# A change to a kernel

A Trainium2 kernel in Tile for eight cores. Each change is traced through the code before it is run; then its result is given, and at the end why.

## The inputs

From the reference program:

~~~python
kernel_name = 'mk_seq_preln_d1_jaxref_r8_dd3721'
_drawn_inputs = setup_float32
def setup_float32(seed: int=0):
    np.random.seed(seed)
    _w = jnp.asarray
    def _L0_attn_setup():
        import jax, jax.numpy as jnp
        import numpy as np
        B, L, D_IN, D_OUT, H, WIN = (1, 256, 128, 128, 16, 64)
        D_H = D_OUT // H
        key = jax.random.key(0)
        ks = jax.random.split(key, 5)
        s = 0.02
        return {'x': jax.random.normal(ks[0], (B, L, D_IN), dtype=jnp.float32), 'Wq': jax.random.normal(ks[1], (D_IN, D_OUT), dtype=jnp.float32) * s, 'Wk': jax.random.normal(ks[2], (D_IN, D_OUT), dtype=jnp.float32) * s, 'Wv': jax.random.normal(ks[3], (D_IN, D_OUT), dtype=jnp.float32) * s, 'Wo': jax.random.normal(ks[4], (D_OUT, D_IN), dtype=jnp.float32) * s}
    _L0_attn_in = _L0_attn_setup()
    def _L0_ffn_setup():
        import jax, jax.numpy as jnp
        import numpy as np
        TOP_K = 2
        CAPACITY_FACTOR = 1.0
        key = jax.random.key(0)
        ks = jax.random.split(key, 4)
        sl, bs, hs, ffn, E = (256, 8, 128, 512, 8)
        x = jax.random.normal(ks[0], (sl, bs, hs), dtype=jnp.float32)
        w_router = jax.random.normal(ks[1], (hs, E), dtype=jnp.float32) * 0.02
        w1 = jax.random.normal(ks[2], (E, hs, ffn), dtype=jnp.float32) * 0.02
        w2 = jax.random.normal(ks[3], (E, ffn, hs), dtype=jnp.float32) * 0.02
        bias = jnp.zeros((1, 1, hs), dtype=jnp.float32)
        return {'x': x, 'w_router': w_router, 'w1': w1, 'w2': w2, 'bias': bias}
    _L0_ffn_in = _L0_ffn_setup()
    _d = {'L0_attn_x': _L0_attn_in['x'], 'L0_attn_Wq': _L0_attn_in['Wq'], 'L0_attn_Wk': _L0_attn_in['Wk'], 'L0_attn_Wv': _L0_attn_in['Wv'], 'L0_attn_Wo': _L0_attn_in['Wo'], 'L0_ffn_w_router': _L0_ffn_in['w_router'], 'L0_ffn_w1': _L0_ffn_in['w1'], 'L0_ffn_w2': _L0_ffn_in['w2'], 'L0_ffn_bias': _L0_ffn_in['bias']}
    _x0 = _d['L0_attn_x']
    _d['L0_attn_x'] = jax.random.normal(jax.random.fold_in(jax.random.key(0), 1), (8, 1024, 128), dtype=_x0.dtype)
    del _x0
    return _d
def setup_float32(seed=0):
    import zlib
    import numpy as np
    out = dict(_drawn_inputs(seed))
    spreads = {'L0_ffn_bias': (0.0, 0.1)}
    factors = {'L0_attn_Wq': 8.0,
     'L0_attn_Wk': 8.0,
     'L0_attn_Wv': 8.0,
     'L0_attn_Wo': 7.971,
     'L0_ffn_w_router': 5.303,
     'L0_ffn_w1': 4.756,
     'L0_ffn_w2': 4.689}
    for name, (base, spread) in spreads.items():
        noise = np.random.default_rng([zlib.crc32(name.encode()), seed]).standard_normal(out[name].shape)
        drawn = base * np.exp(spread * noise) if base else spread * noise
        out[name] = jnp.asarray(drawn.astype(out[name].dtype))
    for name, factor in factors.items():
        out[name] = (out[name] * factor).astype(out[name].dtype)
    return out
def setup_inputs():
    return {k: jnp.asarray(v).astype(jnp.bfloat16) for k, v in setup_float32(0).items()}
~~~

## The kernel

This version passes the check below.

~~~python
import ml_dtypes
import numpy as np
import concourse.bass as bass
from concourse import mybir
F32 = mybir.dt.float32
BF16 = mybir.dt.bfloat16
F16 = mybir.dt.float16
ALU = mybir.AluOpType
AF = mybir.ActivationFunctionType
AX = mybir.AxisListType
CORES = ("core_a", "core_b", "hbm")
SSCALE = 2.0**-16
def input_shard_spec():
    return {"L0_attn_x": (CORES, None, None)}
def _consts():
    p = np.arange(128)
    s = p // 32
    i = p % 32
    ident = np.eye(128)
    selT = (i[:, None] == i[None, :]).astype(np.float32)
    c = np.arange(96)
    age = c[None, :] - i[:, None]
    tri = np.where((age >= 0) & (age < 64), 0.0, -30000.0)
    tri4 = np.tile(tri, (1, 4))
    hm = np.repeat(((p // 8) % 4)[:, None] == np.arange(4)[None, :], 32, axis=1)
    vm = np.repeat(s[:, None] == np.arange(4)[None, :], 8, axis=1)
    ca = np.concatenate([ident, selT, tri4, hm, vm], 1).astype(np.float16)
    iota = np.tile((1000 + np.tile(np.arange(64), 8))[None, :], (128, 1))
    lstrict = (p[:, None] < p[None, :]).astype(np.float32)
    cb = np.concatenate([lstrict, iota], 1).astype(np.float16)
    tb = np.tile(-1e-6 * np.arange(8), (128, 2))
    cf = tb.astype(np.float32)
    sones = (((np.arange(32) // 8)[None, :] == s[:, None]) * SSCALE).astype(ml_dtypes.bfloat16)
    lt = np.repeat((np.arange(8)[None, :] < np.arange(8)[:, None]), 8, axis=1)
    return ca, cb, cf, sones, lt.astype(np.float32)
def kernel(tc, ins, outs):
    nc = tc.nc
    x, out = ins["L0_attn_x"], outs[0]
    pid = nc.sync.partition_id()
    ca_d, cb_d, cf_d, so_d, lt_d = [nc.inline_tensor(a, name=f"cst{k}") for k, a in enumerate(_consts())]
    Q = range(4)
    with (
        tc.tile_pool(name="w", bufs=1) as wp,
        tc.tile_pool(name="act", bufs=1) as ap,
        tc.tile_pool(name="tmp", bufs=2) as tp,
        tc.tile_pool(name="psb", bufs=2, space=bass.MemoryType.PSUM) as pb,
        tc.tile_pool(name="psa", bufs=2, space=bass.MemoryType.PSUM) as pa,
        tc.tile_pool(name="pss", bufs=2, space=bass.MemoryType.PSUM) as pss,
    ):
        big = lambda: pb.tile([128, 2, 512], F32, name="big")
        accb = lambda: pa.tile([128, 512], F32, name="accb")
        sm = lambda: pss.tile([128, 512], F32, name="sm")
        sm16 = lambda: pss.tile([128, 1024], F16, name="sm16", tag="sm")
        xv = x[0].rearrange("(q p c) d -> p q c d", q=4, c=2)
        xs = [ap.tile([128, 2, 128], BF16, name=f"xs{q}") for q in Q]
        ca = wp.tile([128, 800], F16, name="ca")
        cf = wp.tile([128, 16], F32, name="cf")
        cb = wp.tile([128, 640], F16, name="cb")
        sones = wp.tile([128, 32], BF16, name="sones")
        wqkv = [wp.tile([128, 128], BF16, name=f"wqkv{k}") for k in range(4)]
        wr = wp.tile([128, 8], BF16, name="wr")
        bias = wp.tile([128, 128], BF16, name="bias")
        lt = wp.tile([128, 64], F32, name="lt")
        w1 = wp.tile([128, 8, 512], BF16, name="w1")
        w2 = wp.tile([128, 8, 4, 128], BF16, name="w2")
        nc.sync.dma_start(out=xs[0][:], in_=xv[:, 0])
        nc.scalar.dma_start(out=ca[:, 0:128], in_=ca_d[:, 0:128])
        nc.sync.dma_start(out=xs[1][:], in_=xv[:, 1])
        nc.scalar.dma_start(out=wqkv[0][:], in_=ins["L0_attn_Wq"][:, :])
        nc.sync.dma_start(out=wqkv[1][:], in_=ins["L0_attn_Wk"][:, :])
        nc.scalar.preload_act_table_set("natural_log_exp_and_others")
        nc.sync.dma_start(out=wqkv[2][:], in_=ins["L0_attn_Wv"][:, :])
        nc.sync.dma_start(out=ca[:, 128:800], in_=ca_d[:, 128:800])
        nc.sync.dma_start(out=xs[2][:], in_=xv[:, 2])
        nc.sync.dma_start(out=xs[3][:], in_=xv[:, 3])
        nc.sync.dma_start(out=sones[:], in_=so_d[:, :])
        nc.sync.dma_start(out=wqkv[3][:], in_=ins["L0_attn_Wo"][:, :])
        nc.sync.dma_start(out=wr[:], in_=ins["L0_ffn_w_router"][:, :])
        nc.sync.dma_start(out=cf[:], in_=cf_d[:, :])
        nc.sync.dma_start(out=cb[:], in_=cb_d[:, :])
        nc.sync.dma_start(out=bias[:], in_=ins["L0_ffn_bias"][0].broadcast_to([128, 128]))
        nc.sync.dma_start(out=lt[:], in_=lt_d[bass.ds(pid, 1), :].broadcast_to([128, 64]))
        for e2 in range(2):
            es = slice(4 * e2, 4 * e2 + 4)
            nc.sync.dma_start(out=w1[:, es], in_=ins["L0_ffn_w1"][es].rearrange("e h f -> h e f"))
        for e2 in range(2):
            es = slice(4 * e2, 4 * e2 + 4)
            nc.sync.dma_start(out=w2[:, es], in_=ins["L0_ffn_w2"][es].rearrange("e (f c) h -> f e c h", c=4))
        ident, selT, tri4 = ca[:, 0:128], ca[:, 128:256], ca[:, 256:640]
        hm = ca[:, 640:768].rearrange("p (s i) -> p s i", s=4)
        vm = ca[:, 768:800].rearrange("p (s d) -> p s d", s=4)
        lstrict, iota = cb[:, 0:128], cb[:, 128:640]
        ones = wp.tile([128, 128], F16, name="ones")
        mhalf = wp.tile([128, 2], F32, name="mhalf")
        nc.gpsimd.memset(mhalf[:], -0.5)
        eps = wp.tile([128, 1], F32, name="eps")
        nc.vector.memset(eps[:], 1e-5)
        nc.vector.memset(ones[:], 1.0)
        def bn(src):
            st = tp.tile([128, 2, 6], F32, name="st", bufs=4)
            mv = tp.tile([128, 2, 2], F32, name="mv", bufs=8)
            for c in range(2):
                nc.vector.bn_stats(out=st[:, c], in_=src[:, c])
            for c in range(2):
                nc.vector.bn_aggr(out=mv[:, c], in_=st[:, c])
            return mv
        def rstd_act(mv):
            r = tp.tile([128, 2], F32, name="rstd", bufs=8)
            nc.scalar.activation(r[:], mv[:, :, 1], AF.Ln, bias=eps[:])
            nc.scalar.activation(r[:], r[:], AF.Exp, scale=-0.5)
            return r
        def rstd_pool(mv):
            r = tp.tile([128, 2], F32, name="rstd", bufs=8)
            nc.gpsimd.tensor_scalar(out=r[:], in0=mv[:, :, 1], scalar1=1e-5, scalar2=None, op0=ALU.add)
            nc.gpsimd.tensor_tensor(out=r[:], in0=r[:], in1=mhalf[:], op=ALU.pow)
            return r
        def normalize(src, dst, mv, r):
            for c in range(2):
                nc.vector.tensor_scalar(
                    out=dst[:, c], in0=src[:, c], scalar1=mv[:, c, 0:1], scalar2=r[:, c : c + 1],
                    op0=ALU.subtract, op1=ALU.mult,
                )
        qT = [ap.tile([128, 320], F16, name=f"qT{q}") for q in Q]
        kx = [ap.tile([128, 8, 4, 32], F16, name=f"kx{q}") for q in Q]
        vx = [ap.tile([128, 8, 4, 4, 8], F16, name=f"vx{q}") for q in Q]
        kT = [ap.tile([128, 256], F16, name=f"kT{q}") for q in Q]
        vc = [ap.tile([128, 8, 4, 8], F16, name=f"vc{q}") for q in Q]
        xnT = [ap.tile([128, 256], F16, name=f"xnT{q}") for q in Q]
        nc.gpsimd.memset(qT[3][:, 256:320], 0.0)
        S = {}
        def h_bn(q):
            S["mv", q] = bn(xs[q])
            S["r", q] = rstd_act(S["mv", q])
        def h_norm(q):
            xn = tp.tile([128, 2, 128], F16, name="xn", bufs=3)
            normalize(xs[q], xn, S["mv", q], S["r", q])
            ps = sm16()
            for c in range(2):
                nc.tensor.transpose(ps[:, c * 128 : (c + 1) * 128], xn[:, c], ident)
            S["hps", q] = ps
        def h_qk(q):
            nc.vector.tensor_copy(
                out=xnT[q][:].rearrange("p (t c) -> p c t", c=2),
                in_=S["hps", q][:, 0:256].rearrange("p (c t) -> p c t", c=2),
            )
            ps = sm()
            nc.tensor.matmul(ps[:, 0:256], wqkv[0][:], xnT[q][:], start=True, stop=True)
            nc.tensor.matmul(ps[:, 256:512], wqkv[1][:], xnT[q][:], start=True, stop=True)
            nc.scalar.copy(kT[q][:], ps[:, 256:512])
            nc.scalar.copy(qT[q][:, 0:256], ps[:, 0:256])
            if q:
                nc.gpsimd.tensor_copy(out=qT[q - 1][:, 256:320], in_=qT[q][:, 0:64])
        def h_kx(q):
            nc.vector.tensor_tensor(
                out=kx[q][:],
                in0=kT[q][:].rearrange("p (b i) -> p b i", i=32).unsqueeze(2).broadcast_to([128, 8, 4, 32]),
                in1=hm.unsqueeze(1).broadcast_to([128, 8, 4, 32]), op=ALU.mult,
            )
        def h_v(q):
            ps = sm()
            for b in range(8):
                for s in range(4):
                    nc.tensor.matmul(
                        ps[32 * s : 32 * s + 32, 32 * b : 32 * b + 32], xnT[q][:, 32 * b : 32 * b + 32],
                        wqkv[2][:].rearrange("p (g s d) -> p g s d", g=4, s=4)[:, :, s], start=True, stop=True,
                    )
            nc.scalar.copy(vc[q][:].rearrange("p b g d -> p (b g d)"), ps[:, 0:256])
        def h_vx(q):
            sh = [128, 32, 4, 8]
            nc.vector.tensor_tensor(
                out=vx[q][:].rearrange("p b g s d -> p (b g) s d"),
                in0=vc[q][:].rearrange("p b g d -> p (b g) d").unsqueeze(2).broadcast_to(sh),
                in1=vm.unsqueeze(1).broadcast_to(sh), op=ALU.mult,
            )
        acc = [None] * 4
        first = [0] * 4
        tri2 = tri4.rearrange("p (j k c) -> p j k c", j=4, k=3)[:, :, 0:3:2]
        quads = [slice(32 * g, 32 * g + 32) for g in range(4)]
        def sc(G):
            q, u = divmod(G, 2)
            ps = [big(), big()]
            for g in range(4):
                nc.tensor.matmul(
                    ps[g // 2][:, g % 2, 0:384].rearrange("p (j k c) -> p j k c", j=4, k=3)[:, :, 0:3:2],
                    selT[quads[g]], tri2[quads[g]], start=True, stop=False, skip_group_check=True,
                )
            for j in range(4):
                b = 4 * u + j
                for g in range(4):
                    nc.tensor.matmul(
                        ps[g // 2][:, g % 2, j * 96 : (j + 1) * 96], kx[q][quads[g], b].rearrange("p s i -> p (s i)"),
                        qT[q][quads[g], b * 32 : b * 32 + 96], start=False, stop=True, skip_group_check=True,
                    )
            Ps = []
            for gp in range(2):
                P = tp.tile([128, 2, 384], BF16, name="P", bufs=6)
                nc.scalar.activation(P[:], ps[gp][:, :, 0:384], AF.Exp, scale=8.0**-0.5)
                Ps.append(P)
            S["P", G] = Ps
        def pv(G):
            q, u = divmod(G, 2)
            Ps = S["P", G]
            if G == 0:
                acc[0] = accb()
            if u == 1 and q < 3:
                acc[q + 1] = accb()
            for j in range(4):
                b = 4 * u + j
                gb = 8 * q + b
                for qq in (q, q + 1):
                    lo, hi = max(32 * gb, 256 * qq), min(32 * gb + 96, 256 * qq + 256)
                    if lo >= hi or qq > 3:
                        continue
                    for k in range(2):
                        for g in range(4):
                            lhsT = vx[q][:, b, g].rearrange("p s d -> p (s d)") if k == 0 else sones[:]
                            oo = k * 256 - 256 * qq
                            nc.tensor.matmul(
                                acc[qq][quads[g], lo + oo : hi + oo], lhsT,
                                Ps[g // 2][:, g % 2, j * 96 + lo - 32 * gb : j * 96 + hi - 32 * gb],
                                start=(first[qq] < 4), stop=False, skip_group_check=True,
                            )
                            first[qq] += 1
        x2 = [ap.tile([128, 2, 128], F32, name=f"x2{q}") for q in Q]
        xf = [ap.tile([128, 2, 128], F16, name=f"xf{q}") for q in Q]
        sel = ap.tile([128, 4, 2, 8], F16, name="sel")
        lg = ap.tile([128, 4, 2, 8], F32, name="lg")
        m8 = ap.tile([128, 4, 2, 8], F32, name="m8")
        OH = [ap.tile([128, 2, 8, 64], F16, name=f"OH{q}") for q in Q]
        def p_ctx(q):
            ls = tp.tile([128, 256], F32, name="ls")
            nc.scalar.activation(ls[:], acc[q][:, 256:512], AF.Ln)
            nc.scalar.activation(ls[:], ls[:], AF.Exp, scale=-1.0)
            ctx = ap.tile([128, 256], F16, name=f"ctx{q}")
            nc.vector.scalar_tensor_tensor(
                out=ctx[:], in0=acc[q][:, 0:256], scalar=SSCALE, in1=ls[:], op0=ALU.mult, op1=ALU.mult
            )
            S["ctx", q] = ctx
        def p_res(q):
            ps = sm()
            S["pps", q] = ps
            for c in range(2):
                nc.tensor.matmul(
                    ps[:, c * 128 : c * 128 + 128], S["ctx", q][:].rearrange("p (t c) -> p c t", c=2)[:, c], wqkv[3][:],
                    start=True, stop=True,
                )
            nc.vector.tensor_tensor(
                out=x2[q][:], in0=ps[:, 0:256].rearrange("p (c d) -> p c d", c=2), in1=xs[q][:], op=ALU.add
            )
            S["mv2", q] = bn(x2[q])
            S["r2", q] = rstd_pool(S["mv2", q])
        def p_norm(q):
            normalize(x2[q], xf[q], S["mv2", q], S["r2", q])
            nc.gpsimd.tensor_tensor(
                out=x2[q][:], in0=x2[q][:], in1=bias[:].unsqueeze(1).broadcast_to([128, 2, 128]), op=ALU.add
            )
            xt_ps = S["pps", q][:, 256:384].bitcast(F16)
            for c in range(2):
                nc.tensor.transpose(xt_ps[:, c * 128 : (c + 1) * 128], xf[q][:, c], ident)
        def p_rt(q):
            ps = S["pps", q]
            xfT = tp.tile([128, 256], F16, name="xfT")
            nc.vector.tensor_copy(out=xfT[:], in_=ps[:, 256:384].bitcast(F16))
            for c in range(2):
                nc.tensor.matmul(
                    ps[:, 384 + c * 8 : 392 + c * 8], xfT[:, c * 128 : (c + 1) * 128], wr[:], start=True, stop=True
                )
            nc.vector.tensor_tensor(
                out=lg[:, q], in0=ps[:, 384:400].rearrange("p (c e) -> p c e", c=2),
                in1=cf[:].rearrange("p (c e) -> p c e", c=2), op=ALU.add,
            )
            for c in range(2):
                nc.vector.max(out=m8[:, q, c], in_=lg[:, q, c])
            nc.vector.tensor_tensor(
                out=sel[:, q], in0=lg[:, q], in1=m8[:, q, :, 1:2].broadcast_to([128, 2, 8]), op=ALU.is_ge
            )
            nc.tensor.matmul(
                ps[:, 448:464], lstrict, sel[:, q].rearrange("p c e -> p (c e)"), start=True, stop=True
            )
        def p_qv(q):
            ps = S["pps", q]
            qv = tp.tile([128, 2, 8], F16, name="qv", bufs=4)
            S["qv", q] = qv
            nc.vector.scalar_tensor_tensor(
                out=qv[:], in0=sel[:, q], scalar=1000.0, in1=ps[:, 448:464].rearrange("p (c e) -> p c e", c=2),
                op0=ALU.mult, op1=ALU.add,
            )
        def p_oh(q):
            qv = S["qv", q]
            nc.vector.tensor_tensor(
                out=OH[q][:], in0=qv[:].unsqueeze(3).broadcast_to([128, 2, 8, 64]),
                in1=iota.rearrange("p (e j) -> p e j", e=8).unsqueeze(1).broadcast_to([128, 2, 8, 64]), op=ALU.is_equal,
            )
        W16 = ap.tile([128, 4, 2, 8], F16, name="W16")
        ct = ap.tile([128, 8], F32, name="ct")
        cts = ap.tile([128, 8, 8], F32, name="cts")
        rks = ap.tile([128, 64], F32, name="rks")
        ex = ap.tile([128, 8, 8], F32, name="rex")
        def r_send(cc, recv):
            sh = [128, 4, 2, 8]
            cps = sm()
            nc.tensor.matmul(cps[:, 0:64], ones[:], sel[:].rearrange("p q c e -> p (q c e)"), start=True, stop=True)
            nc.vector.tensor_reduce(
                out=ct[:], in_=cps[:, 0:64].rearrange("p (a e) -> p e a", e=8), axis=AX.X, op=ALU.add
            )
            S["inc"] = cc.remote_dma_broadcast_einops(cts[:], ct[:], remote_sem=recv, repeat="R p f -> S p R f")
            rps = sm()
            rv = rps[:, 0:64].rearrange("p (q c e) -> p q c e", q=4, c=2)
            for c in range(2):
                nc.tensor.matmul(
                    rv, lstrict, sel[:, :, c : c + 1].broadcast_to(sh), start=(c == 0), stop=False, skip_group_check=True
                )
            nc.tensor.matmul(rv[:, :, 1], ident, sel[:, :, 0], start=False, stop=False, skip_group_check=True)
            for q in range(3):
                for c in range(2):
                    nc.tensor.matmul(
                        rps[:, 16 * (q + 1) : 64], ones[:],
                        sel[:, q, c : c + 1].broadcast_to([128, 2 * (3 - q), 8]),
                        start=False, stop=False, skip_group_check=True,
                    )
            nc.vector.tensor_copy(out=rks[:], in_=rps[:, 0:64])
        def r_soft():
            l3 = lg[:].rearrange("p q c e -> p (q c) e")
            m3 = m8[:].rearrange("p q c e -> p (q c) e")
            d = tp.tile([128, 8, 8], F32, name="rd")
            nc.vector.tensor_tensor(out=d[:], in0=l3, in1=m3[:, :, 0:1].broadcast_to([128, 8, 8]), op=ALU.subtract)
            t = tp.tile([128, 8, 8], F32, name="rt")
            tanh = nc.scalar.activation(t[:], d[:], AF.Tanh, scale=0.5)
            nc.vector.tensor_scalar(out=d[:], in0=t[:], scalar1=-1.0, scalar2=1.0, op0=ALU.mult, op1=ALU.add)
            nc.vector.reciprocal(out=d[:], in_=d[:])
            nc.vector.scalar_tensor_tensor(out=ex[:], in0=t[:], scalar=1.0, in1=d[:], op0=ALU.add, op1=ALU.mult)
            se = tp.tile([128, 8], F32, name="se")
            nc.vector.tensor_reduce(out=se[:], in_=ex[:], axis=AX.X, op=ALU.add)
            nc.vector.reciprocal(out=se[:], in_=se[:])
            s3 = sel[:].rearrange("p q c e -> p (q c) e")
            nc.vector.tensor_tensor(out=ex[:], in0=ex[:], in1=se[:].unsqueeze(2).broadcast_to([128, 8, 8]), op=ALU.mult)
            nc.vector.tensor_tensor(out=ex[:], in0=ex[:], in1=s3, op=ALU.mult)
        def r_valid(cc, recv):
            cc.wait_inc(recv, S["inc"], acquire=[cts[:]])
            cm = tp.tile([128, 8, 8], F32, name="cm")
            nc.vector.tensor_tensor(out=cm[:], in0=cts[:], in1=lt[:].rearrange("p (a b) -> p a b", a=8), op=ALU.mult)
            base = tp.tile([128, 8], F32, name="base")
            nc.vector.tensor_reduce(out=base[:], in_=cm[:].rearrange("p r e -> p e r"), axis=AX.X, op=ALU.add)
            rk = tp.tile([128, 8, 8], F32, name="rk")
            nc.vector.tensor_tensor(
                out=rk[:], in0=rks[:].rearrange("p (a e) -> p a e", e=8),
                in1=base[:].unsqueeze(1).broadcast_to([128, 8, 8]), op=ALU.add,
            )
            nc.vector.scalar_tensor_tensor(
                out=W16[:].rearrange("p q c e -> p (q c) e"), in0=rk[:], scalar=2047.5, in1=ex[:],
                op0=ALU.is_lt, op1=ALU.mult,
            )
        mine = [ap.tile([128, 256], BF16, name=f"mine{q}") for q in Q]
        every = [ap.tile([128, 8, 256], BF16, name=f"every{q}") for q in Q]
        def f_gather(q):
            xg = tp.tile([128, 8, 2, 64], F16, name="xg")
            S["xg", q] = xg
            ps = big()
            for c in range(2):
                nc.tensor.matmul(
                    ps[:, c], xf[q][:, c], OH[q][:, c].rearrange("p e j -> p (e j)"), start=True, stop=True
                )
            nc.scalar.copy(xg[:].rearrange("p e c j -> p c e j"), ps[:].rearrange("p c (e j) -> p c e j", e=8))
        def f_up(q, e2):
            ps = big()
            for ee in range(2):
                e = 2 * e2 + ee
                for f in range(4):
                    nc.tensor.matmul(
                        ps[:, ee, f * 128 : f * 128 + 128], w1[:, e].rearrange("p (f c) -> p c f", c=4)[:, f],
                        S["xg", q][:, e].rearrange("p c j -> p (c j)"), start=True, stop=True,
                    )
            h = tp.tile([128, 2, 4, 128], BF16, name="hT", bufs=10)
            nc.scalar.activation(h[:].rearrange("p a f s -> p a (f s)"), ps[:], AF.Gelu_apprx_tanh)
            S["h", q, e2] = h
        def f_oht(q):
            tps = sm16()
            for e in range(8):
                for c in range(2):
                    nc.tensor.transpose(tps[64 * c : 64 * c + 64, 128 * e : 128 * e + 128], OH[q][:, c, e], ident)
            OHT = tp.tile([128, 8, 128], F16, name="OHT")
            nc.vector.tensor_copy(out=OHT[:].rearrange("p e t -> p (e t)"), in_=tps[:])
            S["OHT", q] = OHT
            S["ys", q] = tp.tile([128, 8, 128], F16, name="ys")
        def f_ws(q):
            ps = sm()
            for e in range(8):
                for c in range(2):
                    nc.tensor.matmul(
                        ps[64 * c : 64 * c + 64, e : e + 1], OH[q][:, c, e], W16[:, q, c, e : e + 1],
                        start=True, stop=True,
                    )
            ws = tp.tile([128, 8], F32, name="ws")
            nc.vector.tensor_copy(out=ws[:], in_=ps[:, 0:8])
            S["ws", q] = ws
        def f_down(q, e2):
            if e2 % 2 == 0:
                S["y", q] = accb()
            yv = S["y", q][:].rearrange("p (e d) -> p e d", e=4)
            for ee in range(2):
                e = 2 * e2 + ee
                for f in range(4):
                    nc.tensor.matmul(
                        yv[:, e % 4], S["h", q, e2][:, ee, f], w2[:, e, f], start=(f == 0), stop=(f == 3)
                    )
        def f_ys(q, e4):
            yv = S["y", q][:].rearrange("p (e d) -> p e d", e=4)
            nc.vector.tensor_tensor(
                out=S["ys", q][:, 4 * e4 : 4 * e4 + 4], in0=yv,
                in1=S["ws", q][:, 4 * e4 : 4 * e4 + 4].unsqueeze(2).broadcast_to([128, 4, 128]), op=ALU.mult,
            )
        def f_comb(q):
            ops = big()
            for e in range(8):
                for c in range(2):
                    nc.tensor.matmul(
                        ops[:, c, 0:128], S["OHT", q][64 * c : 64 * c + 64, e], S["ys", q][64 * c : 64 * c + 64, e],
                        start=(e == 0), stop=(e == 7),
                    )
            nc.vector.tensor_tensor(
                out=mine[q][:].rearrange("p (c d) -> p c d", c=2), in0=ops[:, :, 0:128], in1=x2[q][:], op=ALU.add
            )
        def ship(q, cc, sem):
            inc = cc.remote_dma_broadcast_einops(every[q][:], mine[q][:], remote_sem=sem, repeat="R p f -> S p R f")
            cc.wait_inc(sem, inc, acquire=[every[q][:]])
            nc.sync.dma_start(
                out=out[:, 256 * q : 256 * q + 256, :].rearrange("r (p c) d -> p r (c d)", c=2), in_=every[q][:]
            )
        ET = mybir.EngineType
        with tc.collective(
            replica_groups=[list(range(8))], shared_outs=[cts[:]] + [e[:] for e in every], sems=5
        ) as cc, tc.manual_schedule(engines={ET.PE, ET.Activation, ET.DVE}):
            h_bn(0)
            h_bn(1)
            h_norm(0)
            h_qk(0)
            h_norm(1)
            h_kx(0)
            h_v(0)
            h_qk(1)
            sc(0)
            h_vx(0)
            h_kx(1)
            h_v(1)
            h_bn(2)
            h_bn(3)
            h_norm(2)
            sc(1)
            pv(0)
            h_vx(1)
            h_qk(2)
            sc(2)
            pv(1)
            h_kx(2)
            h_v(2)
            h_norm(3)
            p_ctx(0)
            sc(3)
            pv(2)
            h_vx(2)
            h_qk(3)
            p_res(0)
            sc(4)
            pv(3)
            h_kx(3)
            h_v(3)
            p_ctx(1)
            p_norm(0)
            sc(5)
            pv(4)
            h_vx(3)
            p_rt(0)
            p_res(1)
            sc(6)
            pv(5)
            p_ctx(2)
            p_qv(0)
            p_oh(0)
            p_norm(1)
            sc(7)
            pv(6)
            p_res(2)
            p_rt(1)
            f_gather(0)
            pv(7)
            p_ctx(3)
            nc.scalar.preload_act_table_set("gelu_apprx_tanh_and_others")
            p_qv(1)
            p_oh(1)
            p_norm(2)
            p_res(3)
            f_up(0, 0)
            p_rt(2)
            f_up(0, 1)
            p_norm(3)
            p_qv(2)
            f_up(0, 2)
            p_rt(3)
            p_qv(3)
            r_send(cc, cc.sems[0])
            f_up(0, 3)
            f_gather(1)
            r_soft()
            f_oht(0)
            p_oh(2)
            p_oh(3)
            for e2 in range(4):
                f_up(1, e2)
                if e2 == 1:
                    f_down(0, 0)
                    f_down(0, 1)
            f_gather(2)
            r_valid(cc, cc.sems[0])
            for q in Q:
                f_ws(q)
                f_ys(q, 0)
                if q < 2:
                    f_up(q + 2, 0)
                f_down(q, 2)
                if q < 2:
                    f_up(q + 2, 1)
                f_down(q, 3)
                f_ys(q, 1)
                if q < 3:
                    f_oht(q + 1)
                if q < 2:
                    f_up(q + 2, 2)
                if q < 3:
                    f_down(q + 1, 0)
                if q < 2:
                    f_up(q + 2, 3)
                f_comb(q)
                if q < 3:
                    f_down(q + 1, 1)
                if q == 0:
                    f_gather(3)
                ship(q, cc, cc.sems[1 + q])
~~~

## The check

Each version is built for the chip and then run in the instruction-level simulator with its race detector on. The run must end, and the outputs must be finite and agree with the reference within bounds. A version can fail by a data race, a semaphore race, a deadlock, NaN or inf, wrong values, a read of memory that it has not written, or a refusal by the build. The simulator fills memory that was never written with NaN and refuses most reads of bytes that still belong to an earlier tile. Tile gives a tile its slot at its first write; tiles of one tag take their slots in the order in which the code first writes them, while other ready work may be reordered; a deadlock over slots is found when the kernel is built.

## Change 1, to the kernel above

~~~diff
--- before.py
+++ after.py
@@ -128,24 +128,36 @@
         xnT = [ap.tile([128, 256], F16, name=f"xnT{q}") for q in Q]
         nc.gpsimd.memset(qT[3][:, 256:320], 0.0)
         S = {}
+        zr = wp.tile([128, 512], F16, name="zr")
+        nc.vector.memset(zr[:], 0.0)
+        wu = big()
+        for k in range(9):
+            nc.tensor.matmul(wu[:, 0], zr[:, 0:128], zr[:], start=True, stop=True)
         def h_bn(q):
             S["mv", q] = bn(xs[q])
+        def h_rs(q):
             S["r", q] = rstd_act(S["mv", q])
         def h_norm(q):
             xn = tp.tile([128, 2, 128], F16, name="xn", bufs=3)
             normalize(xs[q], xn, S["mv", q], S["r", q])
+            S["xn", q] = xn
+        def h_T(q):
             ps = sm16()
             for c in range(2):
-                nc.tensor.transpose(ps[:, c * 128 : (c + 1) * 128], xn[:, c], ident)
+                nc.tensor.transpose(ps[:, c * 128 : (c + 1) * 128], S["xn", q][:, c], ident)
             S["hps", q] = ps
-        def h_qk(q):
+        def h_xt(q):
             nc.vector.tensor_copy(
                 out=xnT[q][:].rearrange("p (t c) -> p c t", c=2),
                 in_=S["hps", q][:, 0:256].rearrange("p (c t) -> p c t", c=2),
             )
+        def h_qk(q):
             ps = sm()
+            S["qk", q] = ps
             nc.tensor.matmul(ps[:, 0:256], wqkv[0][:], xnT[q][:], start=True, stop=True)
             nc.tensor.matmul(ps[:, 256:512], wqkv[1][:], xnT[q][:], start=True, stop=True)
+        def h_cp(q):
+            ps = S["qk", q]
             nc.scalar.copy(kT[q][:], ps[:, 256:512])
             nc.scalar.copy(qT[q][:, 0:256], ps[:, 0:256])
             if q:
@@ -164,7 +176,13 @@
                         ps[32 * s : 32 * s + 32, 32 * b : 32 * b + 32], xnT[q][:, 32 * b : 32 * b + 32],
                         wqkv[2][:].rearrange("p (g s d) -> p g s d", g=4, s=4)[:, :, s], start=True, stop=True,
                     )
-            nc.scalar.copy(vc[q][:].rearrange("p b g d -> p (b g d)"), ps[:, 0:256])
+            S["v", q] = ps
+        def h_vc(q, dve=False):
+            ps = S["v", q]
+            if dve:
+                nc.vector.tensor_copy(out=vc[q][:].rearrange("p b g d -> p (b g d)"), in_=ps[:, 0:256])
+            else:
+                nc.scalar.copy(vc[q][:].rearrange("p b g d -> p (b g d)"), ps[:, 0:256])
         def h_vx(q):
             sh = [128, 32, 4, 8]
             nc.vector.tensor_tensor(
@@ -191,6 +209,9 @@
                         ps[g // 2][:, g % 2, j * 96 : (j + 1) * 96], kx[q][quads[g], b].rearrange("p s i -> p (s i)"),
                         qT[q][quads[g], b * 32 : b * 32 + 96], start=False, stop=True, skip_group_check=True,
                     )
+            S["sc", G] = ps
+        def ex_(G):
+            ps = S["sc", G]
             Ps = []
             for gp in range(2):
                 P = tp.tile([128, 2, 384], BF16, name="P", bufs=6)
@@ -227,16 +248,19 @@
         lg = ap.tile([128, 4, 2, 8], F32, name="lg")
         m8 = ap.tile([128, 4, 2, 8], F32, name="m8")
         OH = [ap.tile([128, 2, 8, 64], F16, name=f"OH{q}") for q in Q]
-        def p_ctx(q):
+        def p_ls(q):
             ls = tp.tile([128, 256], F32, name="ls")
+            S["ls", q] = ls
             nc.scalar.activation(ls[:], acc[q][:, 256:512], AF.Ln)
             nc.scalar.activation(ls[:], ls[:], AF.Exp, scale=-1.0)
+        def p_ctx(q):
+            ls = S["ls", q]
             ctx = ap.tile([128, 256], F16, name=f"ctx{q}")
             nc.vector.scalar_tensor_tensor(
                 out=ctx[:], in0=acc[q][:, 0:256], scalar=SSCALE, in1=ls[:], op0=ALU.mult, op1=ALU.mult
             )
             S["ctx", q] = ctx
-        def p_res(q):
+        def p_wo(q):
             ps = sm()
             S["pps", q] = ps
             for c in range(2):
@@ -244,6 +268,8 @@
                     ps[:, c * 128 : c * 128 + 128], S["ctx", q][:].rearrange("p (t c) -> p c t", c=2)[:, c], wqkv[3][:],
                     start=True, stop=True,
                 )
+        def p_res(q):
+            ps = S["pps", q]
             nc.vector.tensor_tensor(
                 out=x2[q][:], in0=ps[:, 0:256].rearrange("p (c d) -> p c d", c=2), in1=xs[q][:], op=ALU.add
             )
@@ -254,17 +280,24 @@
             nc.gpsimd.tensor_tensor(
                 out=x2[q][:], in0=x2[q][:], in1=bias[:].unsqueeze(1).broadcast_to([128, 2, 128]), op=ALU.add
             )
+        def p_T(q):
             xt_ps = S["pps", q][:, 256:384].bitcast(F16)
             for c in range(2):
                 nc.tensor.transpose(xt_ps[:, c * 128 : (c + 1) * 128], xf[q][:, c], ident)
-        def p_rt(q):
+        def p_xf(q):
             ps = S["pps", q]
             xfT = tp.tile([128, 256], F16, name="xfT")
+            S["xfT", q] = xfT
             nc.vector.tensor_copy(out=xfT[:], in_=ps[:, 256:384].bitcast(F16))
+        def p_lg(q):
+            ps = S["pps", q]
+            xfT = S["xfT", q]
             for c in range(2):
                 nc.tensor.matmul(
                     ps[:, 384 + c * 8 : 392 + c * 8], xfT[:, c * 128 : (c + 1) * 128], wr[:], start=True, stop=True
                 )
+        def p_rt(q):
+            ps = S["pps", q]
             nc.vector.tensor_tensor(
                 out=lg[:, q], in0=ps[:, 384:400].rearrange("p (c e) -> p c e", c=2),
                 in1=cf[:].rearrange("p (c e) -> p c e", c=2), op=ALU.add,
@@ -274,6 +307,8 @@
             nc.vector.tensor_tensor(
                 out=sel[:, q], in0=lg[:, q], in1=m8[:, q, :, 1:2].broadcast_to([128, 2, 8]), op=ALU.is_ge
             )
+        def p_rk(q):
+            ps = S["pps", q]
             nc.tensor.matmul(
                 ps[:, 448:464], lstrict, sel[:, q].rearrange("p c e -> p (c e)"), start=True, stop=True
             )
@@ -285,9 +320,9 @@
                 out=qv[:], in0=sel[:, q], scalar=1000.0, in1=ps[:, 448:464].rearrange("p (c e) -> p c e", c=2),
                 op0=ALU.mult, op1=ALU.add,
             )
-        def p_oh(q):
+        def p_oh(q, eng=None):
             qv = S["qv", q]
-            nc.vector.tensor_tensor(
+            (eng or nc.vector).tensor_tensor(
                 out=OH[q][:], in0=qv[:].unsqueeze(3).broadcast_to([128, 2, 8, 64]),
                 in1=iota.rearrange("p (e j) -> p e j", e=8).unsqueeze(1).broadcast_to([128, 2, 8, 64]), op=ALU.is_equal,
             )
@@ -296,14 +331,18 @@
         cts = ap.tile([128, 8, 8], F32, name="cts")
         rks = ap.tile([128, 64], F32, name="rks")
         ex = ap.tile([128, 8, 8], F32, name="rex")
+        def r_cnt():
+            cps = sm()
+            S["cps"] = cps
+            nc.tensor.matmul(cps[:, 0:64], ones[:], sel[:].rearrange("p q c e -> p (q c e)"), start=True, stop=True)
         def r_send(cc, recv):
-            sh = [128, 4, 2, 8]
-            cps = sm()
-            nc.tensor.matmul(cps[:, 0:64], ones[:], sel[:].rearrange("p q c e -> p (q c e)"), start=True, stop=True)
+            cps = S["cps"]
             nc.vector.tensor_reduce(
                 out=ct[:], in_=cps[:, 0:64].rearrange("p (a e) -> p e a", e=8), axis=AX.X, op=ALU.add
             )
             S["inc"] = cc.remote_dma_broadcast_einops(cts[:], ct[:], remote_sem=recv, repeat="R p f -> S p R f")
+        def r_rank():
+            sh = [128, 4, 2, 8]
             rps = sm()
             rv = rps[:, 0:64].rearrange("p (q c e) -> p q c e", q=4, c=2)
             for c in range(2):
@@ -356,10 +395,13 @@
             xg = tp.tile([128, 8, 2, 64], F16, name="xg")
             S["xg", q] = xg
             ps = big()
+            S["gps", q] = ps
             for c in range(2):
                 nc.tensor.matmul(
                     ps[:, c], xf[q][:, c], OH[q][:, c].rearrange("p e j -> p (e j)"), start=True, stop=True
                 )
+        def f_xg(q):
+            ps, xg = S["gps", q], S["xg", q]
             nc.scalar.copy(xg[:].rearrange("p e c j -> p c e j"), ps[:].rearrange("p c (e j) -> p c e j", e=8))
         def f_up(q, e2):
             ps = big()
@@ -370,7 +412,7 @@
                         ps[:, ee, f * 128 : f * 128 + 128], w1[:, e].rearrange("p (f c) -> p c f", c=4)[:, f],
                         S["xg", q][:, e].rearrange("p c j -> p (c j)"), start=True, stop=True,
                     )
-            h = tp.tile([128, 2, 4, 128], BF16, name="hT", bufs=10)
+            h = tp.tile([128, 2, 4, 128], BF16, name="hT", bufs=12)
             nc.scalar.activation(h[:].rearrange("p a f s -> p a (f s)"), ps[:], AF.Gelu_apprx_tanh)
             S["h", q, e2] = h
         def f_oht(q):
@@ -378,6 +420,9 @@
             for e in range(8):
                 for c in range(2):
                     nc.tensor.transpose(tps[64 * c : 64 * c + 64, 128 * e : 128 * e + 128], OH[q][:, c, e], ident)
+            S["tps", q] = tps
+        def f_ohc(q):
+            tps = S["tps", q]
             OHT = tp.tile([128, 8, 128], F16, name="OHT")
             nc.vector.tensor_copy(out=OHT[:].rearrange("p e t -> p (e t)"), in_=tps[:])
             S["OHT", q] = OHT
@@ -390,13 +435,16 @@
                         ps[64 * c : 64 * c + 64, e : e + 1], OH[q][:, c, e], W16[:, q, c, e : e + 1],
                         start=True, stop=True,
                     )
+            S["wps", q] = ps
+        def f_wsc(q):
+            ps = S["wps", q]
             ws = tp.tile([128, 8], F32, name="ws")
             nc.vector.tensor_copy(out=ws[:], in_=ps[:, 0:8])
             S["ws", q] = ws
         def f_down(q, e2):
             if e2 % 2 == 0:
-                S["y", q] = accb()
-            yv = S["y", q][:].rearrange("p (e d) -> p e d", e=4)
+                S["y", q, e2 // 2] = accb()
+            yv = S["y", q, e2 // 2][:].rearrange("p (e d) -> p e d", e=4)
             for ee in range(2):
                 e = 2 * e2 + ee
                 for f in range(4):
@@ -404,19 +452,22 @@
                         yv[:, e % 4], S["h", q, e2][:, ee, f], w2[:, e, f], start=(f == 0), stop=(f == 3)
                     )
         def f_ys(q, e4):
-            yv = S["y", q][:].rearrange("p (e d) -> p e d", e=4)
+            yv = S["y", q, e4][:].rearrange("p (e d) -> p e d", e=4)
             nc.vector.tensor_tensor(
                 out=S["ys", q][:, 4 * e4 : 4 * e4 + 4], in0=yv,
                 in1=S["ws", q][:, 4 * e4 : 4 * e4 + 4].unsqueeze(2).broadcast_to([128, 4, 128]), op=ALU.mult,
             )
         def f_comb(q):
             ops = big()
+            S["ops", q] = ops
             for e in range(8):
                 for c in range(2):
                     nc.tensor.matmul(
                         ops[:, c, 0:128], S["OHT", q][64 * c : 64 * c + 64, e], S["ys", q][64 * c : 64 * c + 64, e],
                         start=(e == 0), stop=(e == 7),
                     )
+        def f_out(q):
+            ops = S["ops", q]
             nc.vector.tensor_tensor(
                 out=mine[q][:].rearrange("p (c d) -> p c d", c=2), in0=ops[:, :, 0:128], in1=x2[q][:], op=ALU.add
             )
@@ -432,106 +483,175 @@
         ) as cc, tc.manual_schedule(engines={ET.PE, ET.Activation, ET.DVE}):
             h_bn(0)
             h_bn(1)
+            h_rs(0)
+            h_rs(1)
             h_norm(0)
+            h_T(0)
+            h_xt(0)
             h_qk(0)
             h_norm(1)
+            h_T(1)
+            h_v(0)
+            h_cp(0)
+            h_vc(0)
+            h_xt(1)
+            h_qk(1)
             h_kx(0)
-            h_v(0)
-            h_qk(1)
+            h_cp(1)
             sc(0)
+            ex_(0)
+            h_bn(2)
+            h_bn(3)
+            h_v(1)
             h_vx(0)
             h_kx(1)
-            h_v(1)
-            h_bn(2)
-            h_bn(3)
+            h_rs(2)
+            h_rs(3)
+            h_vc(1)
+            sc(1)
+            ex_(1)
             h_norm(2)
-            sc(1)
+            h_T(2)
+            h_norm(3)
             pv(0)
+            h_xt(2)
             h_vx(1)
+            h_T(3)
             h_qk(2)
+            h_cp(2)
             sc(2)
+            ex_(2)
+            h_xt(3)
+            h_kx(2)
             pv(1)
-            h_kx(2)
+            h_qk(3)
             h_v(2)
-            h_norm(3)
+            h_cp(3)
+            h_vc(2, True)
+            sc(3)
+            ex_(3)
+            h_vx(2)
+            h_kx(3)
+            pv(2)
+            h_v(3)
+            h_vc(3, True)
+            p_ls(0)
             p_ctx(0)
-            sc(3)
-            pv(2)
-            h_vx(2)
-            h_qk(3)
+            sc(4)
+            ex_(4)
+            h_vx(3)
+            pv(3)
+            p_wo(0)
             p_res(0)
-            sc(4)
-            pv(3)
-            h_kx(3)
-            h_v(3)
+            p_ls(1)
             p_ctx(1)
+            sc(5)
+            ex_(5)
+            pv(4)
+            p_wo(1)
             p_norm(0)
-            sc(5)
-            pv(4)
-            h_vx(3)
-            p_rt(0)
             p_res(1)
             sc(6)
+            p_T(0)
+            ex_(6)
             pv(5)
+            p_xf(0)
+            p_lg(0)
+            p_rt(0)
+            p_norm(1)
+            p_ls(2)
             p_ctx(2)
+            sc(7)
+            p_rk(0)
+            p_T(1)
+            ex_(7)
+            pv(6)
             p_qv(0)
             p_oh(0)
-            p_norm(1)
-            sc(7)
-            pv(6)
+            p_xf(1)
+            p_lg(1)
+            p_wo(2)
+            p_rt(1)
             p_res(2)
-            p_rt(1)
+            p_rk(1)
+            p_qv(1)
+            pv(7)
             f_gather(0)
-            pv(7)
+            p_ls(3)
+            nc.scalar.preload_act_table_set("gelu_apprx_tanh_and_others")
+            f_xg(0)
             p_ctx(3)
-            nc.scalar.preload_act_table_set("gelu_apprx_tanh_and_others")
-            p_qv(1)
-            p_oh(1)
             p_norm(2)
+            p_wo(3)
             p_res(3)
+            p_T(2)
             f_up(0, 0)
+            p_xf(2)
+            p_lg(2)
             p_rt(2)
             f_up(0, 1)
+            p_rk(2)
             p_norm(3)
             p_qv(2)
+            p_T(3)
             f_up(0, 2)
+            p_xf(3)
+            p_lg(3)
             p_rt(3)
+            f_oht(0)
+            r_cnt()
+            p_rk(3)
+            r_send(cc, cc.sems[0])
             p_qv(3)
-            r_send(cc, cc.sems[0])
             f_up(0, 3)
+            p_oh(1)
             f_gather(1)
+            f_xg(1)
+            f_ohc(0)
+            f_down(0, 0)
+            f_down(0, 1)
+            f_down(0, 2)
+            r_rank()
+            f_up(1, 0)
             r_soft()
-            f_oht(0)
+            f_down(0, 3)
+            f_up(1, 1)
             p_oh(2)
+            f_oht(1)
             p_oh(3)
-            for e2 in range(4):
-                f_up(1, e2)
-                if e2 == 1:
-                    f_down(0, 0)
-                    f_down(0, 1)
+            f_ohc(1)
+            f_up(1, 2)
             f_gather(2)
+            f_xg(2)
+            f_up(1, 3)
             r_valid(cc, cc.sems[0])
+            f_ws(0)
+            f_wsc(0)
+            f_up(2, 0)
             for q in Q:
-                f_ws(q)
                 f_ys(q, 0)
-                if q < 2:
-                    f_up(q + 2, 0)
-                f_down(q, 2)
+                f_ys(q, 1)
+                if q < 3:
+                    f_ws(q + 1)
+                    f_wsc(q + 1)
+                    f_down(q + 1, 0)
+                    f_down(q + 1, 1)
                 if q < 2:
                     f_up(q + 2, 1)
-                f_down(q, 3)
-                f_ys(q, 1)
+                f_comb(q)
+                f_out(q)
                 if q < 3:
-                    f_oht(q + 1)
+                    f_down(q + 1, 2)
                 if q < 2:
                     f_up(q + 2, 2)
+                    f_oht(q + 2)
+                    f_ohc(q + 2)
                 if q < 3:
-                    f_down(q + 1, 0)
+                    f_down(q + 1, 3)
                 if q < 2:
                     f_up(q + 2, 3)
-                f_comb(q)
-                if q < 3:
-                    f_down(q + 1, 1)
                 if q == 0:
                     f_gather(3)
+                    f_xg(3)
+                    f_up(3, 0)
                 ship(q, cc, cc.sems[1 + q])
~~~

### Trace

Step 1. The diff, hunk by hunk.
- Warm-up: `zr` in `wp` (1 KiB per partition), `wu = big()`, nine matmuls into one bank.
- Head split: `h_rs`, `h_T`, `h_xt`, `h_qk`, `h_cp`; PSUM is handed on through `S["hps"]` and `S["qk"]`, tag `sm`.
- `h_v` loses its copy; `h_vc` reads `S["v", q]` on ACT or DVE.
- `sc` split into `sc` and `ex_`, over two `big` tiles.
- `p_ctx` split off `p_ls`; `p_res` off `p_wo`; `p_norm` off `p_T`; `p_rt` off `p_xf`, `p_lg`, `p_rk`. All of the last group work on `S["pps", q]`, one `sm` tile.
- `p_oh` gains `eng`, which no call passes.
- `r_send` split into `r_cnt` (writes `cps = sm()`), `r_send` (reads it), `r_rank` (`rps = sm()`).
- `f_gather`/`f_xg`, `f_oht`/`f_ohc`, `f_ws`/`f_wsc`, `f_comb`/`f_out` splits; `hT` bufs 10 to 12; `S["y"]` keyed by half.
- The call order inside `manual_schedule` is rewritten.

Step 2. Warm-up. `zr` is memset before the matmuls read it. Operands are F16 [128,128] and [128,512] into 512 fp32, one bank. `wu` is never read, so its slot is free after the ninth matmul. The space added is `zr` at 1 KiB and two `hT` buffers of 2 KiB, 5 KiB in all. The large residents include `w1` 8 KiB, `w2` 8 KiB, four `every` of 4 KiB, four `OH` of 2 KiB, four `vx` and four `kx` of 2 KiB each, and `hT` now 24 KiB; the whole stands well under the roughly 208 KiB the Trainium skill gives as usable. Closed.

Step 3. PSUM capacity. `big` is two banks with two buffers, 4 banks; `accb` 2; `sm` 2, with `sm16` on `tag="sm"`. The sum is 8 of 8 banks. So tag `sm` has exactly two slots, and the new order must respect them.

Step 4. Walk of `sm` in the head, PE order. The walk takes each new tile to need the tile two before it to be released, though the other slot, once released, would serve as well.
- #1 `h_T(0)`, #2 `h_qk(0)`, #3 `h_T(1)` needs #1, read by `h_xt(0)`: listed earlier.
- #4 `h_v(0)` needs #2, read by `h_cp(0)`, which is listed after `h_v(0)`. Does this cycle? `h_cp(0)` runs on ACT and needs only the q/k matmuls; it precedes `h_vc(0)` on ACT. PE merely waits. No cycle.
- #5 `h_qk(1)` needs `h_xt(1)`; #6 `h_v(1)` needs `h_vc(0)`; #7 `h_T(2)` needs `h_cp(1)`; #8 `h_T(3)` needs `h_vc(1)`; #9 `h_qk(2)` needs `h_xt(2)`; #10 `h_qk(3)` needs `h_xt(3)`; #11 `h_v(2)` needs `h_cp(2)`; #12 `h_v(3)` needs `h_cp(3)`. Every one is listed earlier.

Step 5. Walk of `sm` through the projection. #13 `p_wo(0)` needs #11, read by `h_vc(2, True)` on DVE, earlier. #14 `p_wo(1)` needs `h_vc(3, True)`. #15 `p_wo(2)` needs pps 0 finished: its last reader is `p_qv(0)`, listed before `p_wo(2)`. #16 `p_wo(3)` needs pps 1 finished: `p_qv(1)` is listed before. So pps 2 and pps 3 now hold both slots.

Step 6. The router tail, in the printed order:
`p_rt(3)`, `f_oht(0)`, `r_cnt()`, `p_rk(3)`, `r_send(cc, cc.sems[0])`, `p_qv(3)`, `f_up(0, 3)`, `p_oh(1)`, `f_gather(1)`, `f_xg(1)`, `f_ohc(0)`.
#17 is `tps = sm16()` in `f_oht(0)`. It needs pps 2, whose last reader `p_qv(2)` comes earlier. It takes that slot.
#18 is `cps` in `r_cnt`. The two slots now hold pps 3 (#16) and `tps` (#17). Which of the two can be freed before `cps` is written?

Step 7. First route, pps 3. It is still to be written by `p_rk(3)`: `nc.tensor.matmul(ps[:, 448:464], lstrict, ...)` with `ps = S["pps", q]`, then read by `p_qv(3)`. `p_rk(3)` is a PE instruction listed after `r_cnt`, and PE is named in `tc.manual_schedule(engines={ET.PE, ET.Activation, ET.DVE})`. The matmul of `r_cnt` is ahead of it in PE order and is waiting for the slot that `p_rk(3)` and `p_qv(3)` would release. That is a cycle on this route.

Step 8. Second route, `tps`. Its reader is `f_ohc(0)`, a DVE `tensor_copy`. DVE order puts the `tensor_reduce` of `r_send`, which reads `cps[:, 0:64]`, before `p_qv(3)`, `p_oh(1)` and `f_ohc(0)`. That reduce needs the `r_cnt` matmul, which is waiting for the slot. A cycle again. DVE is named in `manual_schedule` too, so nothing written behind the reduce can overtake it.

Step 9. Could the schedule move `p_rk(3)` ahead of `r_cnt`? With the three engines under `manual_schedule`, the written order of each stands as the name and its engine set show. The builder's source is not printed. In the passing version the rank matmul sat in `p_rt(3)` and `p_qv(3)` preceded `r_send`; `f_oht(0)` followed `r_send`, so `cps` took pps 2's slot and `rps` took pps 3's. The new order removes both of those conditions.

Step 10. Remaining tags, briefly. `accb`: `acc[2]` at `pv(3)` needs `p_ctx(0)`; `acc[3]` at `pv(5)` needs `p_ctx(1)`; `f_down(0, 0)` needs `p_ctx(2)`, `f_down(0, 2)` needs `p_ctx(3)`; `f_down(1, 0)` and `f_down(1, 2)` need `f_ys(0, 0)` and `f_ys(0, 1)`. All listed earlier. `big`: each `sc(G+1)` follows `ex_(G)`, and `f_gather(0)` follows `ex_(7)`. `xg` 2 waits for the `f_up(0, *)` calls, `xg` 3 for the `f_up(1, *)` calls, listed before. `OHT` and `ys` of q=2 come after `f_comb(0)`.

Step 11. New names. `S["xn"]`, `S["qk"]`, `S["v"]`, `S["sc"]`, `S["ls"]`, `S["xfT"]`, `S["gps"]`, `S["tps"]`, `S["wps"]`, `S["ops"]` and `S["cps"]` are each set before their first read in the call list. The DVE read of PSUM in `h_vc` is legal by the PSUM access table of the Trainium skill. No value fault shows.

Step 12. Weighing. The `sm` cycle at `r_cnt` holds for either slot and does not depend on timing; it would be met while slots are assigned at build, ahead of any simulated race or value. The forecast is a deadlock over the two `sm` slots, with doubt left only for a builder freedom to move `p_rk(3)` forward.

Verdict before the run: it deadlocks (chance of passing: 4 in 100).

### Result

The version deadlocked.

~~~text
concourse.bass_interp.DeadlockException: Deadlock detected!
Tile sm_1165 (needed by I-1166, InstMatmult from kernel.py::337) is waiting for a slot of tag 'sm' (without tag= or offset=, a tile's tag is its name) of pool 'pss' (bufs=2); all of that tag's slots are held by sm16_1148, sm_1076.
If the tiles on a line above must be live at the same time, raise bufs= for their tag or give some of them another tag.
Core 0, ins I-1167, InstMatmult from kernel.py::312 deadlocked waiting for instruction I-1166, InstMatmult from kernel.py::337 to start in instruction I-1167
Core 0, ins I-1168, InstTensorReduce from kernel.py::340 deadlocked waiting for instruction I-1166, InstMatmult from kernel.py::337 to complete in instruction I-1168
Core 0, ins I-1169, InstRemoteDMABroadcastHostgenTriggerAnt from kernel.py::343 deadlocked waiting for instruction I-1168, InstTensorReduce from kernel.py::340 to complete in instruction I-1169
Core 0, ins I-1171, InstTensorScalarPtr from kernel.py::319 deadlocked waiting for instruction I-1167, InstMatmult from kernel.py::312 to complete in instruction I-1171
Core 0, ins I-1171, InstTensorScalarPtr from kernel.py::319 deadlocked waiting for instruction I-1168, InstTensorReduce from kernel.py::340 to start in instruction I-1171
Core 0, ins I-1173, InstMatmult from kernel.py::411 deadlocked waiting for instruction I-1167, InstMatmult from kernel.py::312 to start in instruction I-1173
Core 0, ins I-1174, InstMatmult from kernel.py::411 deadlocked waiting for instruction I-1173, InstMatmult from kernel.py::411 to start in instruction I-1174
Core 0, ins I-1175, InstMatmult from kernel.py::411 deadlocked waiting for instruction I-1173, InstMatmult from kernel.py::411 to start in instruction I-1175
Core 0, ins I-1176, InstMatmult from kernel.py::411 deadlock
~~~

## Trying a fix

Steps 6 to 8 found it. `sm_1165`, written by I-1166 at line 337, is `cps` in `r_cnt`; `sm16_1148` is `tps`, `sm_1076` `S["pps", 3]`. I-1167 (312) is `p_rk(3)`, I-1168 (340) the reduce, I-1171 (319) `p_qv(3)`. Both releasing calls must precede `cps` and its reader. The message is cut.

~~~diff
--- before.py
+++ after.py
@@ -600,8 +600,8 @@
             p_rt(3)
             f_oht(0)
+            p_rk(3)
             r_cnt()
-            p_rk(3)
+            p_qv(3)
             r_send(cc, cc.sems[0])
-            p_qv(3)
             f_up(0, 3)
             p_oh(1)
~~~

On PE `p_rk(3)` now precedes `r_cnt`, and on DVE `p_qv(3)` precedes the reduce, so `pps` 3 is released and `cps` takes its slot while `tps` stays live. Later `rps`, the `tps` tiles and the `wps` tiles each find an older `sm` tile whose reader is listed earlier. The two slots and all space totals are unchanged. The remaining risk is a race or value fault that the build-time deadlock hid; the order of the other tags shows none. Chance of passing: 90 in 100.

The patched version passed the check.

The run confirms the cure for the check: `cps` gets the slot of pps 3 while `tps` stays live, and no second fault shows (the patched version was not run on a chip). It gives up a little of the change's order: the count matmul stands behind `p_rk(3)`, and the send's reduce behind `p_qv(3)`. The "must precede" in the text before the patch is too strong: `f_oht(0)` placed after `p_qv(3)` would also break the cycle.

## Why change 1 failed

The deciding rule comes from the code's two `sm` buffers and the engines that `manual_schedule` keeps in written order: on such engines a new tile of a full tag can be written only if a holder's last reader waits for nothing behind that write. Before the change, `p_qv(3)` stood ahead of `r_send` and `f_oht(0)` behind it, so neither slot that the counts and ranks needed was held by a tile whose reader came later.

On a chip. The build stops while the instructions are being ordered, so no program exists and nothing reaches a chip.

The trace in hindsight. The forecast was right, by the real cause. Steps 6, 7 and 8 decided it, and all three hold. Of the second route the printed part of the message shows the waiting reduce but not `f_ohc(0)`, which follows from the DVE order. The 1 KiB and 4 KiB that Step 2 adds recount correctly. Step 9 left open whether the builder might move `p_rk(3)` forward; the result settles that it did not. The trace named no second fault, and the patched version, which passed, showed none.

To carry over. When a split or reordering places a new first write of a PSUM tag between two uses of an older tile of that tag, list the tiles holding its slots at that write and check that some holder's last reader waits neither for that write nor, through the order of any engine, for an instruction that depends on it.
